# Moving the fill of the constant-one rows in the layer-1 key operand from the start-load lane to the head of the SP program

A Trainium2 kernel in raw Bass, reviewed for correctness before it was run.

## The reference

~~~python
import numpy as np
import jax
import jax.numpy as jnp
def _softmax(x, axis=-1):
    return jax.nn.softmax(x, axis=axis)
def _gelu(x):
    return jax.nn.gelu(x, approximate=True)
def _silu(x):
    return jax.nn.silu(x)
def _sigmoid(x):
    return jax.nn.sigmoid(x)
def _layernorm(x, axis=-1, eps=1e-05):
    m = jnp.mean(x, axis=axis, keepdims=True)
    v = jnp.var(x, axis=axis, keepdims=True)
    return (x - m) / jnp.sqrt(v + eps)
def _scatter_add(tgt, idx, src, axis=0):
    return tgt.at[idx].add(src)
def _segment_sum(src, seg, n):
    return jax.ops.segment_sum(src, seg, n)
kernel_name = 'mk_seq_preln_d2_jaxref_r4_024835'
def setup_inputs(seed: int=0):
    np.random.seed(seed)
    _w = jnp.asarray
    def _L0_attn_setup():
        import jax, jax.numpy as jnp
        import numpy as np
        HEADS = 8
        K_SIZE = 64
        key = jax.random.key(seed)
        k1, k2, k3, k4 = jax.random.split(key, 4)
        B, C, D = (4, 512, 256)
        return {'x': jax.random.normal(k1, (B, C, D), dtype=jnp.float32), 'Mq': jax.random.normal(k2, (D, HEADS * K_SIZE), dtype=jnp.float32) * 0.02, 'Mk': jax.random.normal(k3, (D, HEADS * K_SIZE), dtype=jnp.float32) * 0.02, 'Mv': jax.random.normal(k4, (D, 256), dtype=jnp.float32) * 0.02}
    _L0_attn_in = _L0_attn_setup()
    def _L0_ffn_setup():
        import jax, jax.numpy as jnp
        import numpy as np
        BLOCK = 16
        _GRID = jnp.array([0.0, 0.5, 1.0, 1.5, 2.0, 3.0, 4.0, 6.0], dtype=jnp.float32)
        _MID = jnp.array([0.25, 0.75, 1.25, 1.75, 2.5, 3.5, 5.0], dtype=jnp.float32)
        def fp4_quant_dequant(x):
            shape = x.shape
            xb = x.reshape(shape[:-1] + (shape[-1] // BLOCK, BLOCK))
            scale = jnp.max(jnp.abs(xb), axis=-1, keepdims=True) / 6.0
            scale = jnp.maximum(scale, jnp.float32(1e-12))
            xn = xb / scale
            idx = jnp.searchsorted(_MID, jnp.abs(xn))
            q = _GRID[idx] * jnp.sign(xn) * scale
            return q.reshape(shape)
        def fp4_linear(x, w):
            xq = fp4_quant_dequant(x)
            wq = fp4_quant_dequant(w)
            return jnp.einsum('bsk,nk->bsn', xq, wq)
        key = jax.random.key(seed)
        k1, k2, k3, k4 = jax.random.split(key, 4)
        H, I = (256, 704)
        x = jax.random.normal(k1, (4, 1024, H), dtype=jnp.float32)
        w_gate = jax.random.normal(k2, (I, H), dtype=jnp.float32) * 0.02
        w_up = jax.random.normal(k3, (I, H), dtype=jnp.float32) * 0.02
        w_down = jax.random.normal(k4, (H, I), dtype=jnp.float32) * 0.02
        return {'x': x, 'w_gate': w_gate, 'w_up': w_up, 'w_down': w_down}
    _L0_ffn_in = _L0_ffn_setup()
    def _L1_attn_setup():
        import jax, jax.numpy as jnp
        import numpy as np
        DIM = 256
        HEADS = 16
        HD = DIM // HEADS
        EPS = 1e-05
        def _ln(x, g, b):
            mu = jnp.mean(x, axis=-1, keepdims=True)
            var = jnp.var(x, axis=-1, keepdims=True)
            return (x - mu) * jax.lax.rsqrt(var + EPS) * g + b
        key = jax.random.key(seed)
        ks = jax.random.split(key, 7)
        s = 0.02
        return {'x': jax.random.normal(ks[0], (2, 512, DIM), dtype=jnp.float32), 'w_qkv': jax.random.normal(ks[1], (DIM, 3 * DIM), dtype=jnp.float32) * s, 'b_qkv': jnp.zeros((3 * DIM,), dtype=jnp.float32), 'g_q': jnp.ones((HD,), dtype=jnp.float32), 'be_q': jnp.zeros((HD,), dtype=jnp.float32), 'g_k': jnp.ones((HD,), dtype=jnp.float32), 'be_k': jnp.zeros((HD,), dtype=jnp.float32), 'w_proj': jax.random.normal(ks[2], (DIM, DIM), dtype=jnp.float32) * s, 'b_proj': jnp.zeros((DIM,), dtype=jnp.float32)}
    _L1_attn_in = _L1_attn_setup()
    def _L1_ffn_setup():
        import jax, jax.numpy as jnp
        import numpy as np
        TOP_K = 2
        EPS = 1e-06
        key = jax.random.key(seed)
        ks = jax.random.split(key, 6)
        B_, T, D = (8, 512, 256)
        E, R_ = (8, 16)
        scale = 1.0 / np.sqrt(D)
        x = jax.random.normal(ks[0], (B_, T, D), dtype=jnp.float32)
        W = jax.random.normal(ks[1], (D, D), dtype=jnp.float32) * scale
        b = jax.random.normal(ks[2], (D,), dtype=jnp.float32)
        R = jax.random.normal(ks[3], (E, D), dtype=jnp.float32) * scale
        A = jax.random.normal(ks[4], (E, R_, D), dtype=jnp.float32) * scale
        B = jax.random.normal(ks[5], (D, R_), dtype=jnp.float32)[None] * jnp.ones((E, 1, 1), jnp.float32)
        B = jax.random.normal(ks[5], (E, D, R_), dtype=jnp.float32) * (1.0 / np.sqrt(R_))
        return {'x': x, 'W': W, 'b': b, 'R': R, 'A': A, 'B': B}
    _L1_ffn_in = _L1_ffn_setup()
    _d = {'L0_attn_x': _L0_attn_in['x'], 'L0_attn_Mq': _L0_attn_in['Mq'], 'L0_attn_Mk': _L0_attn_in['Mk'], 'L0_attn_Mv': _L0_attn_in['Mv'], 'L0_ffn_w_gate': _L0_ffn_in['w_gate'], 'L0_ffn_w_up': _L0_ffn_in['w_up'], 'L0_ffn_w_down': _L0_ffn_in['w_down'], 'L1_attn_w_qkv': _L1_attn_in['w_qkv'], 'L1_attn_b_qkv': _L1_attn_in['b_qkv'], 'L1_attn_g_q': _L1_attn_in['g_q'], 'L1_attn_be_q': _L1_attn_in['be_q'], 'L1_attn_g_k': _L1_attn_in['g_k'], 'L1_attn_be_k': _L1_attn_in['be_k'], 'L1_attn_w_proj': _L1_attn_in['w_proj'], 'L1_attn_b_proj': _L1_attn_in['b_proj'], 'L1_ffn_W': _L1_ffn_in['W'], 'L1_ffn_b': _L1_ffn_in['b'], 'L1_ffn_R': _L1_ffn_in['R'], 'L1_ffn_A': _L1_ffn_in['A'], 'L1_ffn_B': _L1_ffn_in['B']}
    _x0 = _d['L0_attn_x']
    _d['L0_attn_x'] = jax.random.normal(jax.random.fold_in(jax.random.key(seed), 1), (8, 1024, 256), dtype=_x0.dtype)
    del _x0
    return _d
def reference(L0_attn_x, L0_attn_Mq, L0_attn_Mk, L0_attn_Mv, L0_ffn_w_gate, L0_ffn_w_up, L0_ffn_w_down, L1_attn_w_qkv, L1_attn_b_qkv, L1_attn_g_q, L1_attn_be_q, L1_attn_g_k, L1_attn_be_k, L1_attn_w_proj, L1_attn_b_proj, L1_ffn_W, L1_ffn_b, L1_ffn_R, L1_ffn_A, L1_ffn_B):
    def _L0_attn_ref(x, Mq, Mk, Mv):
        import jax, jax.numpy as jnp
        import numpy as np
        HEADS = 8
        K_SIZE = 64
        B, C, _ = x.shape
        H, K = (HEADS, K_SIZE)
        V = Mv.shape[1] // H
        q = (x @ Mq).reshape(B, H, C, K)
        k = (x @ Mk).reshape(B, H, C, K)
        v = (x @ Mv).reshape(B, H, C, V)
        scores = jnp.einsum('bhqk,bhck->bhqc', q, k).reshape(B * H, C, C)
        att = jax.nn.softmax(scores / jnp.sqrt(jnp.float32(K)), axis=1)
        att4 = att.reshape(B, C, H, C)
        out = jnp.einsum('bqhc,bhcd->bqhd', att4, v)
        return out.reshape(B, C, H * V)
    def _L0_ffn_ref(x, w_gate, w_up, w_down):
        import jax, jax.numpy as jnp
        import numpy as np
        BLOCK = 16
        _GRID = jnp.array([0.0, 0.5, 1.0, 1.5, 2.0, 3.0, 4.0, 6.0], dtype=jnp.float32)
        _MID = jnp.array([0.25, 0.75, 1.25, 1.75, 2.5, 3.5, 5.0], dtype=jnp.float32)
        def fp4_quant_dequant(x):
            shape = x.shape
            xb = x.reshape(shape[:-1] + (shape[-1] // BLOCK, BLOCK))
            scale = jnp.max(jnp.abs(xb), axis=-1, keepdims=True) / 6.0
            scale = jnp.maximum(scale, jnp.float32(1e-12))
            xn = xb / scale
            idx = jnp.searchsorted(_MID, jnp.abs(xn))
            q = _GRID[idx] * jnp.sign(xn) * scale
            return q.reshape(shape)
        def fp4_linear(x, w):
            xq = fp4_quant_dequant(x)
            wq = fp4_quant_dequant(w)
            return jnp.einsum('bsk,nk->bsn', xq, wq)
        gate = fp4_linear(x, w_gate)
        y = fp4_linear(x, w_up)
        h = jax.nn.silu(gate) * y
        return fp4_linear(h, w_down)
    def _L1_attn_ref(x, w_qkv, b_qkv, g_q, be_q, g_k, be_k, w_proj, b_proj):
        import jax, jax.numpy as jnp
        import numpy as np
        DIM = 256
        HEADS = 16
        HD = DIM // HEADS
        EPS = 1e-05
        def _ln(x, g, b):
            mu = jnp.mean(x, axis=-1, keepdims=True)
            var = jnp.var(x, axis=-1, keepdims=True)
            return (x - mu) * jax.lax.rsqrt(var + EPS) * g + b
        B, N, C = x.shape
        qkv = x @ w_qkv + b_qkv
        qkv = qkv.reshape(B, N, 3, HEADS, HD).transpose(2, 0, 3, 1, 4)
        q, k, v = (qkv[0], qkv[1], qkv[2])
        q = _ln(q, g_q, be_q) * HD ** (-0.5)
        k = _ln(k, g_k, be_k)
        attn = jax.nn.softmax(jnp.einsum('bhqd,bhkd->bhqk', q, k), axis=-1)
        out = jnp.einsum('bhqk,bhkd->bhqd', attn, v)
        out = out.transpose(0, 2, 1, 3).reshape(B, N, C)
        return out @ w_proj + b_proj
    def _L1_ffn_ref(x, W, b, R, A, B):
        import jax, jax.numpy as jnp
        import numpy as np
        TOP_K = 2
        EPS = 1e-06
        base_out = jnp.einsum('btd,od->bto', x, W) + b
        logits = jnp.einsum('btd,ed->bte', x, R)
        gate = jax.nn.softmax(logits, axis=-1)
        E = gate.shape[-1]
        _, idx = jax.lax.top_k(gate, TOP_K)
        mask = jax.nn.one_hot(idx, E, dtype=gate.dtype).sum(axis=-2)
        gate = gate * mask
        gate = gate / (gate.sum(axis=-1, keepdims=True) + EPS)
        h = jnp.einsum('btd,erd->bter', x, A)
        gh = gate[..., None] * h
        lora_out = jnp.einsum('bter,eor->bto', gh, B)
        return base_out + lora_out
    x = L0_attn_x
    x = x + _L0_attn_ref(_layernorm(x, axis=-1), L0_attn_Mq, L0_attn_Mk, L0_attn_Mv)
    x = x + _L0_ffn_ref(_layernorm(x, axis=-1), L0_ffn_w_gate, L0_ffn_w_up, L0_ffn_w_down)
    x = x + _L1_attn_ref(_layernorm(x, axis=-1), L1_attn_w_qkv, L1_attn_b_qkv, L1_attn_g_q, L1_attn_be_q, L1_attn_g_k, L1_attn_be_k, L1_attn_w_proj, L1_attn_b_proj)
    x = x + _L1_ffn_ref(_layernorm(x, axis=-1), L1_ffn_W, L1_ffn_b, L1_ffn_R, L1_ffn_A, L1_ffn_B)
    return x
_drawn_inputs = setup_inputs
def setup_inputs(seed=0):
    import zlib
    import numpy as np
    out = dict(_drawn_inputs(seed))
    spreads = {'L1_attn_b_qkv': (0.0, 0.1),
     'L1_attn_g_q': (1.0, 0.6),
     'L1_attn_be_q': (0.0, 0.8),
     'L1_attn_g_k': (1.0, 0.6),
     'L1_attn_be_k': (0.0, 0.8),
     'L1_attn_b_proj': (0.0, 0.1)}
    factors = {'L0_attn_Mq': 4.581, 'L0_attn_Mk': 5.292}
    for name, (base, spread) in spreads.items():
        noise = np.random.default_rng([zlib.crc32(name.encode()), seed]).standard_normal(out[name].shape)
        drawn = base * np.exp(spread * noise) if base else spread * noise
        out[name] = jnp.asarray(drawn.astype(out[name].dtype))
    for name, factor in factors.items():
        out[name] = (out[name] * factor).astype(out[name].dtype)
    return out
~~~

## The kernel before

This version passed the check below.

Parts that the change does not touch are left out, as marked.

~~~python
from collections import namedtuple
from contextlib import ExitStack
import numpy as np
import concourse.bass as bass
from concourse import mybir
F32 = mybir.dt.float32
F16 = mybir.dt.float16
I32 = mybir.dt.int32
U32 = mybir.dt.uint32
ALU = mybir.AluOpType
ACT = mybir.ActivationFunctionType
AXX = mybir.AxisListType.X
NB = 8
NT = 8
D = 256
FI = 704
FH = FI // 2
EPS = 1e-5
EXPMASK = 0x7F800000
MAGIC = 1.5 * 2.0 ** 22
NUDGE = 1.0 - 2.0 ** -23
SAFE = 60.0
WS, AS, HS = 64.0, 16.0, 16.0
# ... lines 24 to 27 left out
START = [-29.7, -18.0, -7.51, 5.11, 17.08, 29.07, 40.58, 52.72, 64]
PLACES = {
# ... lines 30 to 225 left out
    ('DVE', 'moe_M', 7, 0): (17.119, 17.119),
    ('DVE', 'moe_M', 7, 1): (32.149, 32.149),
    ('DVE', 'moe_M', 0): (),
    ('DVE', 'moe_M', 1): (),
    ('DVE', 'moe_M', 2): (),
    ('DVE', 'moe_M', 3): (),
    ('DVE', 'moe_M', 4): (),
    ('DVE', 'moe_M', 5): (),
    ('DVE', 'heads_end'): (-3.185, -0.308, -0.308, -0.308, -0.308, -0.308, -0.308, -0.308, -0.308, -0.308, -0.308, -0.308),
    ('DVE', 'heads_norm_end'): (4.493, 4.493, 10.613, 10.613, 16.668),
    ('DVE', 'heads_by_end'): (7.524, 7.543, 22.187, 22.187),
    ('DVE', 'heads_low_end'): (11.968, 11.968, 23.42, 34.801),
    ('DVE', 'outputs_end'): (59.277, 75.931),
    ('POOL', 'start_rstd'): (9.256, 9.256, 9.256, 9.256),
    ('POOL', 'attn0'): (-0.937, 2.155, 2.155, 6.122, 6.122, 6.122, 8.143, 8.143, 9.727, 12.551, 12.551, 12.551, 13.574, 16.033, 16.365, 16.365,
        18.586, 18.586, 18.586, 21.046, 21.046, 22.225, 22.225, 23.971, 23.971, 25.546, 25.96, 27.881, 28.204, 28.204, 31.644, 33.345, 35.239, 35.257,
        35.257, 35.257, 37.156, 37.156, 39.022, 39.022, 40.445, 43.074, 43.307, 44.318, 45.922, 46.681, 47.631, 49.326, 51.254, 51.254, 51.254,
        52.379, 53.519, 53.831, 56.562, 56.562, 56.562, 58.124, 60.565, 66.224, 66.224, 67.824, 67.824, 67.824),
    ('POOL', 'attn0', 0): (-2.173, 0.931, 0.931, 3.515, 3.515, 3.515, 9.86, 9.86, 9.86, 10.687, 10.687, 10.687, 10.687, 18.348, 18.348, 18.348,
        22.009, 22.009, 22.009, 25.32, 25.32, 25.32, 25.32, 25.32, 25.32, 25.554, 25.554, 25.554, 30.383, 30.383, 32.073, 34.043, 34.043, 35.68,
        36.61, 36.61, 38.672, 38.672, 39.858, 40.275, 40.275, 41.052, 42.824, 42.824, 43.343, 46.195, 46.195, 47.948, 53.272, 55.739, 55.739, 55.739,
        55.739, 55.739, 55.739, 55.739, 55.739, 59.176, 64.071, 64.071, 64.071, 64.071, 64.071, 64.071),
    ('POOL', 'attn0', 1): (-13.767, -10.406, -10.406, -8.876, -8.876, -8.876, -7.116, -5.641, -5.488, -4.372, -2.916, -1.591, 0.05, 0.05, 0.05, 0.05,
        1.741, 2.522, 5.8, 6.969, 6.969, 7.89, 7.89, 7.89, 10.032, 13.192, 13.192, 13.192, 13.192, 13.192, 13.192, 25.053, 25.053, 26.559, 27.751,
        30.939, 30.939, 30.939, 32.253, 35.489, 41.691, 41.85, 41.85, 41.85, 44.53, 49.606, 49.606, 49.606, 49.606, 52.081, 53.33, 53.33, 53.33,
        53.33, 55.234, 56.168, 59.686, 59.686, 59.686, 61.154, 61.479, 61.479, 64.926, 64.926),
    ('POOL', 'prep'): (67.935,),
    ('POOL', 'prep_weights'): (-6.229, 3.738, 3.738, 3.738, 3.738, 3.738, 3.738, 3.738, 4.77, 4.77, 4.77, 4.77, 4.77, 10.513, 10.513, 10.513, 10.513,
        15.895, 15.895, 15.895, 15.895, 20.806, 22.405, 23.943, 26.407, 26.407, 26.407, 26.407, 29.005, 29.112, 29.112, 31.383, 31.383, 31.383,
        31.976, 31.976, 35.286, 37.413, 41.416, 41.416, 41.416, 41.416, 41.416, 41.416, 43.072, 43.072, 44.764, 44.764, 46.654, 47.671, 48.222,
        51.973, 51.973, 51.973, 52.356, 57.93),
    ('POOL', 'ffn_in'): (-19.751, -10.38, -9.767, -4.07, 6.621, 16.93),
    ('POOL', 'ffn_in', 0): (-23.912, -7.2, -7.2, 0.378, 3.997, 13.87),
    ('POOL', 'ffn_in', 7): (-20.851, -10.262, -9.918, -5.654, 4.075, 13.66),
    ('POOL', 'ffn'): (7.882, 12.103, 19.336, 24.305, 34.13, 43.176, 49.738, 57.172),
    ('POOL', 'ffn', 0): (8.875, 12.911, 12.911, 14.402, 17.185, 17.185, 17.488, 21.012, 23.538, 27.418, 30.935, 31.785, 37.835, 42.902, 48.634,
        50.017),
    ('POOL', 'ffn', 7): (7.212, 12.772, 18.263, 26.461, 37.516, 41.523, 50.836, 50.836),
    ('POOL', 'spread', '0'): (21.711,),
    ('POOL', 'spread', 'H'): (-4.74,),
    ('POOL', 'spread', '0', 1): (1.551,),
    ('POOL', 'spread', 'H', 0): (-4.814,),
    ('POOL', 'spread', 'H', 7): (-8.212,),
    ('POOL', 'ln0'): (33.976, 33.976, 33.976, 33.976),
    ('POOL', 'ln0', 1): (2.672, 4.541, 5.593, 5.593),
    ('POOL', 'heads'): (-1.832, -1.832, -1.83, 4.695, 4.695, 6.595, 6.595, 9.022, 9.648, 9.648, 12.637, 12.637, 12.637, 17.043, 24.955, 24.955),
    ('POOL', 'heads', 0): (1.987, 1.987, 1.987, 6.387, 7.818, 7.818, 7.818, 7.818, 7.818, 7.818, 7.818, 7.818, 7.818, 7.818, 7.818, 7.818),
    ('POOL', 'heads_norm'): (17.929, 17.929, 17.929, 19.144, 19.144, 19.144, 23.901, 23.901, 25.325, 25.325, 26.753, 29.917, 29.917, 29.917, 34.424,
        34.424, 36.21, 36.21, 36.21, 38.294, 38.294, 38.294, 42.651, 43.512, 44.259, 44.259, 45.931, 47.492, 48.106, 48.106, 51.344, 51.344),
    ('POOL', 'heads_norm', 0): (9.848, 13.291, 13.291, 13.291, 13.291, 17.139, 19.094, 19.094, 21.142, 23.19, 23.19, 30.134, 30.134, 30.134, 31.814,
        36.573, 36.573, 36.573, 38.255, 38.255, 38.59, 40.092, 46.077, 46.077, 46.077, 46.114, 48.124, 48.124, 48.124, 48.439, 49.133, 49.133),
    ('POOL', 'attn1'): (17.97, 40.711, 40.711, 42.731, 56.849, 57.728, 58.127, 63.88),
    ('POOL', 'attn1', 6): (20.236, 36.924, 36.924, 42.252, 51.264, 51.264, 53.238, 70.891),
    ('POOL', 'attn1', 7): (33.029, 33.029, 33.029, 35.699),
    ('POOL', 'moe_rstd'): (11.995,),
    ('POOL', 'moe_rstd', 6): (15.867,),
    ('POOL', 'moe_low'): (16.247, 16.247, 16.873, 16.873),
    ('POOL', 'moe_low', 7, 0): (),
    ('POOL', 'moe_low', 7, 1): (),
    ('POOL', 'moe_low', 6): (),
    ('POOL', 'moe'): (30.426, 30.426, 33.583, 33.583, 39.249, 39.387, 41.218, 41.218),
    ('POOL', 'moe', 6): (32.519, 32.519, 32.519, 32.519, 39.801, 39.801, 39.801, 39.801),
    ('POOL', 'moe', 7, 0): (51.126, 51.126, 51.126, 51.126),
    ('POOL', 'moe', 7, 1): (35.421, 35.421, 35.421, 35.421),
    ('POOL', 'heads_end'): (12.913, 30.526, 30.526, 30.526, 31.045, 38.442, 38.442, 38.442, 38.442, 38.442, 38.442, 38.442, 38.442),
    ('SP', 'start_loads'): (66.862, 70.819, 73.295, 73.951),
    ('SP', 'ln0'): (28.916, 43.914, 63.197),
    ('SP', 'ln0', 0): (47.727,),
    ('SP', 'ln0', 1): (2.364, 2.364, 7.986),
    ('SP', 'projections'): (10.165, 12.142, 19.215, 26.848, 31.374, 40.978),
    ('SP', 'projections', 0): (8.188, 9.814, 18.659, 29.066, 38.258, 38.258),
    ('SP', 'projections', 1): (-11.791, -11.541, 8.272, 11.841, 19.89, 26.889),
    ('SP', 'prep'): (-46.043, -45.041, 12.151, 12.151, 12.151, 15.364, 15.364, 20.804, 21.755, 24.084, 35.512, 35.512, 35.512, 35.512, 44.558, 54.938,
        54.938),
    ('SP', 'ffn_in'): (-4.142, 18.034),
    ('SP', 'ffn_in', 0): (-1.176, 14.175),
    ('SP', 'ffn_in', 7): (-4.589, 28.978),
    ('SP', 'ffn'): (9.523, 13.091, 23.114, 27.274, 41.345, 41.345, 41.345, 59.21),
    ('SP', 'ffn', 0): (5.827, 16.885, 28.985, 38.453, 44.115, 44.115, 58.54, 58.54),
    ('SP', 'ffn', 7): (9.144, 16.622, 23.157, 30.171, 47.976, 47.976, 47.976, 60.168),
    ('SP', 'heads_H'): (8.345, 12.712),
    ('SP', 'heads_H', 0): (-0.315, -0.315),
    ('SP', 'heads_H', 7): (0.605, 0.605),
    ('SP', 'heads_store'): (19.959, 19.959, 19.959, 20.644, 20.644, 20.644, 20.644, 20.644),
    ('SP', 'heads_store', 0): (9.651, 18.98, 18.98, 38.147, 38.147, 38.147, 38.147, 38.147),
    ('SP', 'heads_store', 6): (14.534, 19.285, 19.285, 19.285),
    ('SP', 'heads_store', 7): (),
    ('SP', 'heads'): (29.195, 29.195, 30.489, 32.416, 39.437, 56.949, 56.949, 56.949, 56.949, 56.949),
    ('SP', 'heads', 0): (31.999, 37.678, 37.678, 37.678, 39.091, 44.598, 44.598, 48.555, 48.555),
    ('SP', 'moe_in'): (18.178, 18.178, 18.178, 18.178),
    ('SP', 'moe_in', 6): (17.268, 17.268, 22.515, 22.515),
    ('SP', 'moe_in', 7): (),
    ('SP', 'moe_A'): (66.338, 67.737),
    ('SP', 'moe_A', 6): (62.671, 66.831),
    ('SP', 'moe_A', 7): (36.543,),
    ('SP', 'moe_M'): (14.962, 18.375),
    ('SP', 'moe_M', 6): (8.545, 8.545),
    ('SP', 'moe_M', 7, 0): (9.266,),
    ('SP', 'moe_M', 7, 1): (),
    ('SP', 'moe_out'): (60.227, 63.571, 64.012, 64.012),
    ('SP', 'moe_out', 6): (63.453, 70.104, 70.104, 70.104),
    ('SP', 'moe_out', 7, 0): (45.672, 47.798),
    ('SP', 'moe_out', 7, 1): (44.301, 44.301),
    ('SP', 'heads_end'): (4.807, 16.812, 16.812, 16.812, 16.812, 16.812, 16.812),
}
def timed(engine):
    def of(lane):
        def at(*args):
            keys = [(engine, lane.__name__, *args[:n]) for n in range(len(args), -1, -1)]
            places = next((PLACES[k] for k in keys if k in PLACES), ())
            for _, place in zip(lane(*args), places, strict=True):
                yield place
        return at
    return of
def weave(*lanes):
    at = [[place, k, g] for k, g in enumerate(lanes) for place in [next(g, None)] if place is not None]
    while at:
        first = min(at, key=lambda x: x[:2])
        place = next(first[2], None)
        if place is None:
            at.remove(first)
        else:
            first[0] = place
def build(nc, a, out):
    with ExitStack() as ctx:
        def sb(name, shape, dt=F32):
            return ctx.enter_context(nc.sbuf_tensor(name, shape, dt))
        def sem(name):
            return ctx.enter_context(nc.semaphore(name))
        ident = sb("ident", [128, 128])
        mq = sb("mq", [128, 2, 2, 512], F16)
# ... lines 357 to 385 left out
        K = 1024
# ... lines 387 to 402 left out
        EA = [*(ua((34 + 4 * i) * K, [1024]) for i in range(3)), EA3[:, :]]
        EB = [ub(2 * K * i, [512]) for i in range(8)]
        oTb = ub(16 * K, [1024])
        qop = ub(20 * K, [4, 1024], F16)
        kop = ub(36 * K, [4, 1024], F16)
        xhm, xhh = ub(20 * K, [8, 256]), ub(4 * K, [8, 256])
        tqn = [[ub(at * K + 4 * K * i, [1024]) for i in range(3)] for at in (0, 20)]
# ... lines 410 to 432 left out
        gates, hid = xhb_flat[:, 0:512], xhb_flat[:, 1024:2048]
        at_ = sb("at_", [128, 2, 256])
        at_flat = at_[:].rearrange("p k n -> p (k n)")
        raw["qkv"] = xhb_flat[:, 0:1536].rearrange("p (k n) -> p k n", k=2)
        raw["proj"] = xhb_flat[:, 1536:2048].rearrange("p (k n) -> p k n", k=2)
# ... lines 438 to 450 left out
        LN = "0FHM"
# ... lines 452 to 457 left out
        pS = ctx.enter_context(nc.psum_tensor("pS", [128, 2048], F32))
        pV = ctx.enter_context(nc.psum_tensor("pV", [128, 512], F32))
        pR = ctx.enter_context(nc.psum_tensor("pR", [128, 1536], F32))
        scr = nc.dram_tensor("scr", [2, 2, 2, 256, 1024], F16, kind="Internal").ap()
        between = nc.dram_tensor("between", [2, 1024, 256], F32, kind="Internal").ap()
# ... lines 463 to 471 left out
        keys_late, zeros_in, zeros_end = sem("keys_late"), sem("zeros"), sem("zeros_end")
        keys_in, ones_in = sem("keys"), sem("ones")
        gsm, gmax, gT, ghi, glo, mrow = (sem(n) for n in ("gsm", "gmax", "gT", "ghi", "glo", "mrow"))
        stat_in = {s: sem(f"stat{s}") for s in LN}
# ... lines 476 to 487 left out
        lg_in, gate_in, ex_in, gh_in, xb1_in, xb2_in = (sem(n) for n in ("lg", "gate", "ex", "gh", "xb1", "xb2"))
        one_in = sem("one")
        raw0_in = [sem(f"raw0_{n}") for n in ("mq", "mk", "mv")]
        x_in, x0_in = ([sem(f"{n}_in{i}") for i in range(k)] for n, k in (("x", 2), ("x0", 4)))
# ... lines 492 to 502 left out
        def rows(v):
            return v.rearrange("(a n) -> a n", a=1).to_broadcast([128, v.shape[0]])
        def tiles_of(v):
            return v.rearrange("(t p) d -> p t d", p=128)
# ... lines 507 to 538 left out
        def by_norm(e, tp, t):
            v = qke[tp][:, 512 * t:512 * t + 512].rearrange("p (g d) -> p g d", d=16)
            at = 64 * (tp % 2) + 32 * t
            e.wait_ge(nr_in[tp // 2], 14)
            return e.tensor_tensor(v, v, nye[tp // 2][:, at:at + 32].unsqueeze(2).to_broadcast([128, 32, 16]), ALU.mult)
        def attn0_at(b, p):
            if b != 1 or p >= 64:
# ... lines 546 to 566 left out
        def operands(b, hg):
            return (qop, kop) if b + 1 < NB or hg < 2 else ops_end
        def group_in(b, hg):
            return (fill1[hg % 2], fill1_at(b, hg)) if b + 1 < NB or hg < 2 else (fill1_end[hg % 2], 16 * 14)
# ... lines 571 to 607 left out
        def _(e):
# ... lines 609 to 770 left out
            def general(b, hg):
# ... lines 772 to 778 left out
                if hg == 0:
                    e.wait_ge(keys_in, 384 * b + (384 if b + 1 < NB else 96))
                    e.wait_ge(ones_in, 32)
                if k == 0:
                    e.wait_ge(fin, 1)
                    e.reg_load(reg, flag[0:1, 0:1])
                with e.If_cmp(reg, 0, "IS_NE"):
# ... lines 786 to 792 left out
                    for n, h in enumerate((0, 2, 1, 3)):
                        row, o = head_at(hg, h)
                        for qc in range(8):
                            if n or qc:
                                e.wait_ge(gmax, 32 * k + 8 * n + qc)
                            for kh in range(2):
                                i = e.matmul(pS[:, 512 * kh:512 * kh + 512], q[row:row + 48, o, 128 * qc:128 * qc + 128],
                                             kk_[row:row + 48, o, 512 * kh:512 * kh + 512])
                            i.then_inc(gsm, 1)
                    e.wait_ge(gmax, 32 * k + 32)
# ... lines 803 to 807 left out
            def attn1(b):
                for n in range(67):
                    (hg, qh), c = group_at(b, n // 8), n % 8
                    if n < 64:
# ... lines 812 to 820 left out
                        for hl in range(4):
                            if n or b + 1 == NB:
                                e.wait_ge(e1_in, 256 * b + 4 * (n - 1) + hl + 1)
                            else:
                                e.wait_ge(e0_in, 64 * (b + 2) - (hl < 2))
                            row, o = head_at(hg, hl)
                            e.matmul(pS[:, 512 * hl:512 * hl + 512], kk_[row:row + 50, o, 128 * c:128 * c + 128],
                                     q[row:row + 50, o, 512 * qh:512 * qh + 512]).then_inc(s1_in, 1)
                    yield n + .6
                    if 0 < n < 65:
# ... lines 831 to 987 left out
            def prep_bias():
# ... lines 989 to 991 left out
                for k in range(2):
                    i = e.matmul(bank(u)[:, 0:256], bval[:, k:k + 1].to_broadcast([128, 128]), raw["proj"][:, k, :],
                                 start=(k == 0), stop=(k == 1))
                i.then_inc(r_full[u.bank], 1)
# ... lines 996 to 1281 left out
        def _(e):
# ... lines 1283 to 1308 left out
            def quant(done, n0, src, dst, n, tmp, scales, scale=1.0, free=(), shared=False):
# ... lines 1310 to 1312 left out
                blk = lambda v: v.rearrange("p (b s) -> p b s", s=16)
                wide = lambda v: v[:, 0:nb].unsqueeze(2).to_broadcast([128, nb, 16])
                e.tensor_reduce(am[:, 0:nb], blk(src), AXX, ALU.max, apply_absolute_value=True).then_inc(done, 1)
                yield
# ... lines 1317 to 1525 left out
            def outputs1(b):
                for n in range(8, 67):
                    if n > 8 and (n - 3) % 8 == 7:
# ... lines 1529 to 1538 left out
                        e.wait_ge(rc_in, 8 * b + k + 1)
                        to = at_[:, k % 2, :].rearrange("p (t h d) -> p t h d", t=4, h=4)
                        if b + 1 == NB and k > 3:
                            to = at_flat.rearrange("p (t g h d) -> p g t h d", t=4, g=2, h=4)[:, k % 2]
                        e.tensor_tensor(to,
                                        ar[:, :, :, 0:16], rc.unsqueeze(3).to_broadcast([128, 4, 4, 16]), ALU.mult).then_inc(r_free[u.bank], 1)
                    if (n - 1) % 8 == 7:
                        yield
# ... lines 1547 to 1583 left out
            def moe_gate(b, half_=None):
# ... lines 1585 to 1605 left out
                e.wait_ge(lg_in, 8 * b + ts[-1] + 1)
                e.tensor_tensor(ex, lg, l8[:, :, 0:1].to_broadcast([128, m, 8]), ALU.subtract).then_inc(gate_in, 1)
                yield
                e.wait_ge(ex_in, b + 1 + (half_ or 0))
# ... lines 1610 to 1617 left out
                done += 2 + 2 * m
                it = iota[:, :].unsqueeze(1).to_broadcast([128, m, 8])
                e.wait_ge(gate_in, done)
                e.tensor_tensor(w2, it, ids[:, :, 0:1].to_broadcast([128, m, 8]), ALU.is_equal).then_inc(gate_in, 1)
                e.tensor_tensor(gt, it, ids[:, :, 1:2].to_broadcast([128, m, 8]), ALU.is_equal).then_inc(gate_in, 1)
                e.wait_ge(gate_in, done + 2)
                e.tensor_tensor(gt, gt, w2, ALU.add).then_inc(gate_in, 1)
# ... lines 1625 to 1632 left out
                e.wait_ge(gate_in, done + 7)
                e.tensor_tensor(gt, gt, r8.unsqueeze(2).to_broadcast([128, m, 8]), ALU.mult).then_inc(gate_in, 1)
                yield
                hg_ = hid[:, 128 * ts[0]:128 * ts[0] + 128 * m].rearrange("p (g r) -> p g r", r=16)
# ... lines 1637 to 1640 left out
                e.wait_ge(gate_in, done + 8)
                e.tensor_tensor(hg_, hg_, g_.unsqueeze(2).to_broadcast([128, 8 * m, 16]), ALU.mult).then_inc(gh_in, 1)
                for hf in range(2) if half_ is None else (half_,):
                    yield
# ... lines 1645 to 1755 left out
            def prep_heads():
                yield
                mean = at_[:, 0, :]
                wv = raw["qkv"][:, :, 0:512].rearrange("p k (g d) -> p k g d", d=16)
                bv = bqkv[:, 0:512].rearrange("p (g d) -> p g d", d=16)
# ... lines 1761 to 1765 left out
                e.wait_ge(mean_in, 3)
                e.tensor_tensor(wv, wv, mean[:, 0:64].rearrange("p (k g) -> p k g", k=2).unsqueeze(3).to_broadcast([128, 2, 32, 16]),
                                ALU.add).then_inc(mean_in, 1)
                e.tensor_tensor(bv, bv, mean[:, 64:96].unsqueeze(2).to_broadcast([128, 32, 16]), ALU.add).then_inc(mean_in, 1)
                e.wait_ge(w_hi, 4)
                e.scalar_tensor_tensor(wproj[:, 1, :, :], raw["proj"], WS, wproj[:, 0, :, :], ALU.mult, ALU.subtract).then_inc(w_in, 1)
# ... lines 1772 to 1833 left out
        def _(e):
# ... lines 1835 to 1843 left out
            e.memset(wd[:, :, 5, :], 0.0).then_inc(const_in, 1)
            e.memset(at_[:, 1, :].bitcast(F16), 1.0).then_inc(one_in, 1)
            @timed("POOL")
            def start_rstd(b):
                for tp in range(4):
# ... lines 1849 to 1852 left out
                    e.wait_ge(rstd_in["0"], 2 * tp + 1)
                    e.tensor_tensor(rstd["0"][:, two], var["0"][:, two], half[:, 0:1].to_broadcast([128, 2]), ALU.pow).then_inc(rstd_in["0"], 1)
            @timed("POOL")
            def spread(s, b):
# ... lines 1857 to 1860 left out
                e.wait_ge(rstd_in[s], n + 1)
                e.tensor_tensor(rstd[s][:, :], var[s][:, :], half[:, 0:1].to_broadcast([128, NT]), ALU.pow).then_inc(rstd_in[s], 1)
            @timed("POOL")
            def attn0(b):
                for m in range(64):
# ... lines 1866 to 1872 left out
                    e.wait_ge(rz_in, 64 * b + m + 1)
                    e.tensor_tensor(vs[m % 4], vv[:, :, 32 * c:32 * c + 32], rz[:, c:c + 1].unsqueeze(2).to_broadcast([128, 8, 32]), ALU.mult).then_inc(vs_in, 1)
            @timed("POOL")
            def ln0(b):
# ... lines 1877 to 1885 left out
            def ffn_in(b):
                for hf in range(2):
# ... lines 1888 to 1891 left out
                    e.wait_ge(rstd_in["F"], 4 * b + 2 * hf + 1)
                    e.tensor_tensor(rstd["F"][:, at], var["F"][:, at], half[:, 0:1].to_broadcast([128, 4]), ALU.pow).then_inc(rstd_in["F"], 1)
                    if hf == 0:
                        t0, t1 = tqa
# ... lines 1896 to 1906 left out
            def ffn(b):
                for t in range(NT):
# ... lines 1909 to 1917 left out
                    pair = hlh[b > 0][t % 2]
                    row = h_[b > 0][t % 2]
                    e.tensor_tensor(pair[:, 1, 0:64], row[:, 640:FI], pair[:, 0, 640:FI], ALU.subtract)
                    e.tensor_tensor(pair[:, 1, 64:FI], row[:, 0:640], pair[:, 0, 0:640], ALU.subtract).then_inc(hlh_in, 1)
            @timed("POOL")
            def attn1(b):
                for k in range(8 if b + 1 < NB else 4):
                    hg, qh = group_at(b, k)
                    at, cols = slice(4 * qh, 4 * qh + 4), slice(64 * hg, 64 * hg + 64)
                    v = at_[:, k % 2, :].rearrange("p (t n) -> p t n", t=4)
                    u = ring["oT", b, k]
                    yield
# ... lines 1930 to 1968 left out
            def heads_norm(b):
                for tp in range(4):
# ... lines 1971 to 1989 left out
                    for t in range(2):
                        yield
                        qg = qk[:, 512 * t:512 * t + 512].rearrange("p (g d) -> p g d", d=16)
                        e.tensor_tensor(qg, qg, y[:, 32 * t:32 * t + 32].unsqueeze(2).to_broadcast([128, 32, 16]), ALU.mult).then_inc(hn_in, 1)
                    hl = hilo[tp % 2]
                    for w_ in range(2):
# ... lines 1996 to 2015 left out
            @timed("POOL")
            def moe_rstd(b, hf=None):
                yield
                ts = tiles_in(hf)
                at = slice(ts[0], ts[-1] + 1)
                e.wait_ge(stat_in["M"], 16 * b + 2 * ts[-1] + 2)
                e.tensor_scalar(var["M"][:, at], ag["M"][:, at, 1], EPS, None, ALU.add).then_inc(rstd_in["M"], 1)
                e.wait_ge(rstd_in["M"], 2 * b + 2 * (hf or 0) + 1)
                e.tensor_tensor(rstd["M"][:, at], var["M"][:, at], half[:, 0:1].to_broadcast([128, len(ts)]), ALU.pow).then_inc(rstd_in["M"], 1)
            @timed("POOL")
            def moe(b, hf=None):
                for t in tiles_in(hf):
                    yield
                    if at_end(b, hf) and t == 4:
                        e.wait_ge(lg_in, 8 * NB)
                    e.wait_ge(xh_in["M"], 8 * b + t + 1)
                    e.tensor_tensor(x2_[b][:, t, :], x2_[b][:, t, :], bmoe[:, :], ALU.add).then_inc(xb2_in, 1)
            @timed("POOL")
            def prep_weights():
                for n, (_, _, rn, cols, _) in enumerate(jobs):
                    row, to, t0, t1 = (tqw[4 * (n % 2) + i][0:rn, 0:cols] for i in range(4))
                    m = cols // 16
                    blk = lambda v: v.rearrange("p (b s) -> p b s", s=16)
                    sw, rw = (v[0:rn, 0:m].unsqueeze(2).to_broadcast([rn, m, 16]) for v in scw[n % 2])
                    yield
                    e.wait_ge(ws_in, 5 * n + 4)
                    e.tensor_tensor(blk(t0), blk(row), rw, ALU.mult).then_inc(wq_in, 1)
                    yield
                    e.wait_ge(ws_in, 5 * n + 5)
                    e.tensor_scalar(t1, t1, 1.0, MAGIC, ALU.max, ALU.mult).then_inc(wq_in, 1)
                    yield
                    e.wait_ge(wq_in, 5 * n + 2)
                    e.tensor_tensor(row, t0, t1, ALU.add).then_inc(wq_in, 1)
                    e.wait_ge(wq_in, 5 * n + 3)
                    e.tensor_tensor(t0, row, t1, ALU.subtract).then_inc(wq_in, 1)
                    yield
                    if n > 1:
                        _, _, _, before, _ = jobs[n - 2]
                        u = ring["w", n - 2, 128 * ((before - 1) // 128)]
                        e.wait_ge(r_full[u.bank], u.n)
                    e.wait_ge(wq_in, 5 * n + 4)
                    e.tensor_tensor(blk(to), blk(t0), sw, ALU.mult).then_inc(wq_in, 1)
            @timed("POOL")
            def prep():
                yield
                e.wait_ge(w_in, 11)
                e.tensor_tensor(fl[0:1, 10:12], fl[0:1, 10:12], halfp[0:1, 0:2], ALU.pow).then_inc(half_in, 1)
            def lanes_x(i):
                return [*([placed(1.4, attn1(i - 1))] if within(i - 1) else []), *([ffn_in(i), ffn(i)] if within(i) else []),
                        *([start_rstd(0)] if i < 0 else []), *([spread("0", i + 1), ln0(i + 1)] if 0 <= i and within(i + 1) else [])]
            def lanes_y(i):
                return [*([first(i + 1, attn0)] if within(i + 1) else []), *([placed(-6, prep()), placed(-6, prep_weights())] if i < 0 else []), *([v for lane in (moe_rstd, moe_low, moe) for v in second(i - 1, lane)] if within(i - 1) else []),
                        *([spread("H", i), heads(i), heads_norm(i)] if within(i) and i + 1 < NB else
                          [spread("H", i), heads_end()] if i + 1 == NB else [])]
            phases(lanes_x, lanes_y)
        @block.sync
        def _(e):
            reg = e.alloc_register("flag_sp")
            def load_x(b):
                for t in range(0, NT, 2):
                    e.dma_start(x[b % 2][:, t:t + 2, :], tiles_of(a["L0_attn_x"][b])[:, t:t + 2, :]).then_inc(x_in[b % 2], 16)
            for t, n, name in ((0, 0, "mq"), (2, 1, "mk"), (4, 2, "mv"), (6, None, None)):
                e.dma_start(x[0][:, t:t + 2, :], tiles_of(a["L0_attn_x"][0])[:, t:t + 2, :]).then_inc(x0_in[t // 2], 16)
                if name:
                    e.dma_start(raw[name], r2(a["L0_attn_M" + name[1]])).then_inc(raw0_in[n], 16)
            @timed("SP")
            def start_loads(b):
                yield
                e.wait_ge(one_in, 1)
                for row in (32, 96):
                    e.dma_start(kop[row:row + 18, :, :].rearrange("p a (c n) -> p (a c) n", n=512),
                                at_[row:row + 18, 1, :].bitcast(F16).unsqueeze(1).to_broadcast([18, 8, 512])).then_inc(ones_in, 16)
                yield
                load_x(1)
                yield
                e.dma_start(raw["qkv"], r2(a["L1_attn_w_qkv"])).then_inc(raw1_in, 16)
                e.dma_start(raw["proj"], r2(a["L1_attn_w_proj"])).then_inc(raw1_in, 16)
                e.dma_start(bqkv[:, :], rows(a["L1_attn_b_qkv"][0:512])).then_inc(raw1_in, 16)
                yield
                e.dma_start(bproj[:, :], rows(a["L1_attn_b_proj"])).then_inc(raw1_in, 16)
                for k in range(2):
                    e.dma_start(bval[:, k:k + 1], a["L1_attn_b_qkv"][512 + 128 * k:640 + 128 * k].rearrange(
                        "(p a) -> p a", a=1)).then_inc(raw1_in, 16)
                e.dma_start(bmoe[:, :], rows(a["L1_ffn_b"])).then_inc(raw1_in, 16)
                for c, name in enumerate(("g_q", "be_q", "g_k", "be_k")):
                    e.dma_start(gb[:, c:c + 1], a["L1_attn_" + name].rearrange("(a n) -> a n", a=1).to_broadcast([8, 16])).then_inc(raw1_in, 16)
                e.dma_start(small[:, 0:256], a["L1_ffn_A"].rearrange("n r d -> (n r) d")).then_inc(raw1_in, 16)
                e.dma_start(small[0:8, 256:512], a["L1_ffn_R"]).then_inc(raw1_in, 16)
            def halves(s, b, hf, xT, pairs):
                e.dma_start(half_of(xT, hf), half_of(pairs, hf), transpose=True).then_inc(tr_in[s][hf], 16)
            @timed("SP")
            def ffn_in(b):
                for hf in range(2):
                    yield
                    if b > 1:
                        u = ring["base", b - 2, 7]
                        e.wait_ge(r_full[u.bank], u.n)
                    e.wait_ge(hl_in["F"], 2 * b + hf + 1)
                    halves("F", b, hf, xT1, hlf_[b])
            @timed("SP")
            def ffn(b):
                for t in range(NT):
                    yield
                    if t > 1:
                        u = ring["dn", b, t - 2]
                        e.wait_ge(r_full[u.bank], u.n)
                    e.wait_ge(hlh_in, 8 * b + t + 1)
                    e.dma_start(hT[b > 0][t % 2], hlh[b > 0][t % 2].rearrange("p l n -> p (l n)"), transpose=True).then_inc(trh_in[t % 2], 16)
            @timed("SP")
            def moe_A(b):
                for hf in range(2 if b + 1 < NB else 1):
                    yield
                    if b + 1 < NB:
                        u = ring["gu", b + 1, 7, 1, 1]
                    else:
                        u = ring["base", b - 1, 7]
                    e.wait_ge(r_full[u.bank], u.n)
                    e.wait_ge(hl_in["A"], 8 * b + (7 + hf if b + 1 < NB else 4 + 4 * hf))
                    halves("A", b, hf, xT1, hla[b])
            @timed("SP")
            def moe_M(b, half_=None):
                for hf in range(2) if half_ is None else (half_,) if half_ == 0 else ():
                    yield
                    u = ring["proj", b, tiles_in(half_)[-1]]
                    e.wait_ge(r_full[u.bank], u.n)
                    e.wait_ge(hl_in["M"], 4 * b + 2 * hf + 2)
                    halves("M", b, hf, xT1, hlb if b + 1 < NB else hla[b])
            @timed("SP")
            def heads_H(b):
                for hf in range(2):
                    yield
                    if b:
                        u = ring["v", b - 1, 7]
                        e.wait_ge(r_full[u.bank], u.n)
                    e.wait_ge(hl_in["H"], 4 * b + 2 * hf + 2)
                    halves("H", b, hf, xT2, hlb if b + 1 < NB else hla[b])
            @timed("SP")
# ... lines 2153 to 2218 left out
            def heads_end():
# ... lines 2220 to 2223 left out
                for hf in range(2):
# ... lines 2225 to 2232 left out
                    for par in range(2):
                        for s_ in range(3):
                            at = 64 * par + 16 * s_
                            e.dma_start(kop[at:at + 16, :, cols], scr[b % 2, 1, s_ % 2, 0:128, cols].rearrange(
                                "(h p d) n -> p d h n", p=2, d=16)[par]).then_inc((keys_in, keys_late)[hf], 16)
                    if hf == 0:
# ... lines 2239 to 2251 left out
            def heads(b):
# ... lines 2253 to 2255 left out
                for tp in range(4):
                    yield
                    hl = hilo[tp % 2]
                    if b == 0 and tp == 0:
                        e.wait_ge(ones_in, 32)
                    e.wait_ge(lo1_in, 8 * b + 2 * tp + 2)
                    put(b, tp, hl)
                    yield
                    e.wait_ge(spill[tp % 2], 32 * b + 16 * (tp // 2 + 1))
                    for par in range(2):
                        for s_ in range(3):
                            at = 64 * par + 16 * s_
                            e.dma_start(kop[at:at + 16, :, 256 * tp:256 * tp + 256],
                                        scr[b % 2, 1, s_ % 2, 0:128, 256 * tp:256 * tp + 256].rearrange(
                                            "(h p d) n -> p d h n", p=2, d=16)[par]).then_inc(keys_in, 16)
# ... lines 2271 to 2276 left out
            def no_maxima(b, hg):
                for at in (48, 112):
                    e.dma_start(operands(b, hg)[0][at:at + 2, :, :].rearrange("a h (c n) -> a (h c) n", n=256),
                                wd[64:66, 1, 5, :].unsqueeze(1).to_broadcast([2, 16, 256])).then_inc(zeros_end if hg else zeros_in, 16)
            def queries(b, hg):
                o = 2 * (hg % 2)
# ... lines 2283 to 2305 left out
            def attn1(b):
                for hg in range(4):
                    yield group_step(b, hg) - .1
                    general(b, hg)
                    if hg == 0 and b + 1 == NB:
# ... lines 2311 to 2314 left out
                        for n in (2, 3):
                            for at in (48, 112):
                                e.dma_start(ops_end[1][at:at + 2, 2 * n - 4:2 * n - 2, :],
                                            kop[at:at + 2, 2 * n - 4:2 * n - 2, :]).then_inc(fill1_end[n % 2], 16)
                            queries(b, n)
                    if hg in (1, 2) and b + 1 < NB:
# ... lines 2321 to 2356 left out
_INS = ['L0_attn_x', 'L0_attn_Mq', 'L0_attn_Mk', 'L0_attn_Mv', 'L0_ffn_w_gate', 'L0_ffn_w_up', 'L0_ffn_w_down',
        'L1_attn_w_qkv', 'L1_attn_b_qkv', 'L1_attn_g_q', 'L1_attn_be_q', 'L1_attn_g_k', 'L1_attn_be_k',
        'L1_attn_w_proj', 'L1_attn_b_proj', 'L1_ffn_W', 'L1_ffn_b', 'L1_ffn_R', 'L1_ffn_A', 'L1_ffn_B']
def kernel(**inputs):
# ... lines 2361 to 2366 left out
    for name in _INS:
        v = _np.ascontiguousarray(inputs[name])
        arrays[f"in_{name}"] = v
        args[name] = nc.dram_tensor(f"in_{name}", v.shape, _mybir.dt.from_np(v.dtype), kind="ExternalInput").ap()
    out = nc.dram_tensor("out_0", (8, 1024, 256), _mybir.dt.float32, kind="ExternalOutput").ap()
# ... lines 2372 to 2375 left out
~~~

## The change

The layer-1 attention key operand `kop` needs rows of constant one beside its split keys, and two DMAs copy them from a block of ones that POOL writes into `at_[:, 1, :]`. The change issues those DMAs directly after the first input and weight loads, instead of as the first step of the `start_loads` lane near the end of the opening phase. The lane then has three steps, and its place list loses one entry to match. The aim is to get a small constant transfer out of the way and leave the end of the opening phase to the loads of batch 1 and the layer-1 weights.

~~~diff
--- before.py
+++ after.py
@@ -287,9 +287,9 @@
     ('POOL', 'moe', 6): (32.519, 32.519, 32.519, 32.519, 39.801, 39.801, 39.801, 39.801),
     ('POOL', 'moe', 7, 0): (51.126, 51.126, 51.126, 51.126),
     ('POOL', 'moe', 7, 1): (35.421, 35.421, 35.421, 35.421),
     ('POOL', 'heads_end'): (12.913, 30.526, 30.526, 30.526, 31.045, 38.442, 38.442, 38.442, 38.442, 38.442, 38.442, 38.442, 38.442),
-    ('SP', 'start_loads'): (66.862, 70.819, 73.295, 73.951),
+    ('SP', 'start_loads'): (70.819, 73.295, 73.951),
     ('SP', 'ln0'): (28.916, 43.914, 63.197),
     ('SP', 'ln0', 0): (47.727,),
     ('SP', 'ln0', 1): (2.364, 2.364, 7.986),
     ('SP', 'projections'): (10.165, 12.142, 19.215, 26.848, 31.374, 40.978),
@@ -2077,15 +2077,14 @@
             for t, n, name in ((0, 0, "mq"), (2, 1, "mk"), (4, 2, "mv"), (6, None, None)):
                 e.dma_start(x[0][:, t:t + 2, :], tiles_of(a["L0_attn_x"][0])[:, t:t + 2, :]).then_inc(x0_in[t // 2], 16)
                 if name:
                     e.dma_start(raw[name], r2(a["L0_attn_M" + name[1]])).then_inc(raw0_in[n], 16)
+            e.wait_ge(one_in, 1)
+            for row in (32, 96):
+                e.dma_start(kop[row:row + 18, :, :].rearrange("p a (c n) -> p (a c) n", n=512),
+                            at_[row:row + 18, 1, :].bitcast(F16).unsqueeze(1).to_broadcast([18, 8, 512])).then_inc(ones_in, 16)
             @timed("SP")
             def start_loads(b):
-                yield
-                e.wait_ge(one_in, 1)
-                for row in (32, 96):
-                    e.dma_start(kop[row:row + 18, :, :].rearrange("p a (c n) -> p (a c) n", n=512),
-                                at_[row:row + 18, 1, :].bitcast(F16).unsqueeze(1).to_broadcast([18, 8, 512])).then_inc(ones_in, 16)
                 yield
                 load_x(1)
                 yield
                 e.dma_start(raw["qkv"], r2(a["L1_attn_w_qkv"])).then_inc(raw1_in, 16)
~~~

## The check

The check is the build for the chip, then a run in the instruction-level simulator with its race detector on. The run must end, and the outputs must be finite and agree with the reference within bounds. The ways it can end:

A. it passes
B. a data race: two accesses to the same memory (SBUF, PSUM or DRAM) that nothing orders, a PSUM bank conflict among them
C. a semaphore race: a wait that different increments can meet, or an increment or clear that is not ordered with a wait and can change what the wait sees
D. deadlock or hang: instructions wait on each other for ever, whether the build finds the cycle, the simulator stops, or the run times out
E. NaN or inf turns up in an output or on the way
F. wrong values: finite, but they differ from the reference by more than the check allows
G. a read of memory that was never written or still holds another tile's data, or an access out of bounds
H. the build refuses the kernel: no space, an operand or instruction that the hardware rules do not allow, or a check of the builder such as low-precision accumulation
I. the chip stops the program with an error

## The review, before the run

**1. Reuse of `kop`'s bytes in the opening phase (least trust).** `kop = ub(36 * K, [4, 1024], F16)` covers 36 to 44 KiB of a shared region. The DMAs write partitions 32–49 and 96–113 of it.

Before the change, SP reached them only after its `ln0` step and the first steps of `prep`. Any wait in those earlier steps also protected the write. Now only `one_in` does, so an opening-phase buffer over these bytes would race.

- The visible views are clear: `EB` ends at 16 KiB, `oTb` at 20, `qop` at 28 and `tqn` at 32. `xhm` and `xhh` end at 28 and 12.
- The bytes cannot be loop scratch. Key loads write rows 0–47 and 64–111, so rows 48–49 and 112–113 must hold ones through every batch after a single write.
- That leaves start-only buffers, whose addresses are not shown, among them `raw["mq"]`, `raw["mk"]`, `raw["mv"]` (about 10 KiB) and the eight `tqw` tiles (about 22 KiB at 704 fp32 each). Together they take about 32 KiB and could fit below 36 KiB.
- The old ones step had no wait on the last weight jobs, only `one_in`. If `tqw` lay over `kop`, nothing shown would order the ones write against those jobs, which suggests there is no overlap. This argument is weaker for the `raw` tiles, because later SP waits could have covered those.

**2. Source block.** POOL runs `e.memset(at_[:, 1, :].bitcast(F16), 1.0).then_inc(one_in, 1)`, and SP still runs `e.wait_ge(one_in, 1)` first. The memset writes 512 fp16 values per partition, exactly the 512 that the broadcast repeats 8 times into 4096. `prep_heads` takes `at_[:, 0, :]`, the other half. The attention outputs that rewrite slot 1 come phases later, so an earlier read only widens that margin.

**3. Hang.** SP now blocks near its start on `one_in`. The loads of `x[0]`, `mq`, `mk` and `mv` are already issued above the wait. The visible POOL lines put the memset before any lane, after the `wd` memset. A cycle would need a hidden POOL wait on a later SP action, which is unlikely among constants.

**4. Semaphore counts.** Two DMAs of 16 give `ones_in` 32. PE waits for 32 at `hg == 0`. SP waits for 32 before the first key spill: `if b == 0 and tp == 0`. Each wait needs the full total, so neither can be met by a partial mix of the two DMAs. `one_in` is raised once and awaited once.

**5. Overlap with keys.** The third key split writes rows 32–47 and 96–111, which the ones also cover. A shared queue would not order the two writes. The retained `ones_in` wait in `heads` does, before `put` and the key loads. Later batches and `heads_end` follow that point on SP.

**6. Lane bookkeeping.** `timed` zips strictly. `start_loads` now yields before `load_x(1)`, before `raw["qkv"]` and before `bproj`: three yields for `(70.819, 73.295, 73.951)`. The remaining places are unchanged, so the other loads keep their order in the weave. The removed step waited only on POOL's early memset, so later loads lose no useful ordering.

**7. Shapes and legality.** The access patterns are copied unchanged: `[18, 8, 512]` on both sides, fp16, with a broadcast source only. The destination names each element once. The partition comes from dim 0, and no cast is involved.

**8. Values and unwritten reads.** The same ones reach the same rows, so numerics are unchanged. PE still waits before reading them. An ordered later overwrite would give wrong values, but it would need the same hidden overlap as item 1.

The visible lines close the source, the counts, the key overwrite and the lane length. The hidden start buffers stay a real doubt, but the persistence of the rows and the unguarded old write favour dedicated bytes.

Chances: A 0.64, B 0.25, C 0.01, D 0.03, E 0.01, F 0.03, G 0.01, H 0.01, I 0.01.

Forecast: A.

## The result

The version passed the check. It also gave the right result on a Trainium2 chip.

## Which parts matter

Each of these was run through the same check:

- the change without its part at lines 291 to 291 (from `('SP', 'start_loads'): (66.862, 70.819, 73.295, 73.951),`) of the kernel before: was refused by the build ("ValueError: zip() argument 2 is longer than argument 1 /   line 584, in phases: weave(*(placed(129.5 * i + at, lane) for i in range(-1, NB + 1) for at, lanes in ((0, lanes_x), (65.5, lanes_y)) /   line 344, in weave: place = next(first[2], None)")
- the change without its part at lines 2081 to 2087 (from `@timed("SP")`) of the kernel before: was refused by the build ("ValueError: zip() argument 2 is shorter than argument 1 /   line 584, in phases: weave(*(placed(129.5 * i + at, lane) for i in range(-1, NB + 1) for at, lanes in ((0, lanes_x), (65.5, lanes_y)) /   line 344, in weave: place = next(first[2], None)")

## Why

The move keeps every ordering that the two DMAs into `kop` need. What it drops is the SP program that used to run before them.

**Source.** POOL writes the block with `e.memset(at_[:, 1, :].bitcast(F16), 1.0).then_inc(one_in, 1)`. SP still runs `e.wait_ge(one_in, 1)` directly above the DMAs. A slot of 256 fp32 holds 512 fp16 values, and the broadcast `[18, 8, 512]` covers the 4096 values of each `kop` row. Hoisting the DMAs without this wait would have let them read `at_` before its first write (not run).

**Destination.** The write covers partitions 32–49 and 96–113. Key loads start at `at = 64 * par + 16 * s_` and are 16 rows long, so their third split hits rows 32–47 and 96–111 again. SP orders the two writes with `e.wait_ge(ones_in, 32)` under `if b == 0 and tp == 0`, ahead of `put` and the key loads. Two DMAs of 16 make 32, so the wait needs both in full. SP's program order would not replace it: the Trainium skill's page "DMA: Bandwidth & Descriptors" states that sharing a queue does not order the writes of two DMAs and that the completion semaphore does.

**Reuse of the source.** Attention outputs later rewrite slot 1 of `at_`. The first batch's key loads are issued only after `ones_in` reaches 32. They raise `keys_in` by 4 × 2 × 3 × 16 = 384, the value PE awaits in `e.wait_ge(keys_in, 384 * b + (384 if b + 1 < NB else 96))`. PE also waits for `ones_in` itself. Scores that follow these waits therefore follow the DMA's read of `at_`. The PE lines that place the call are left out.

**Hang.** SP now stops near its head until POOL's memset is done. The loads of `x[0]` and of the three raw weights are issued above the wait. The visible POOL code puts the memset ahead of its lanes. The run ended, so no hidden POOL wait closes a cycle.

**Other users of the bytes.** `kop` lies at 36 to 44 KiB of its region. The visible `ub` views below it end at 32 KiB. Rows 48–49 and 112–113 must stay ones after this single fill: the last batch still copies them with `kop[at:at + 2, 2 * n - 4:2 * n - 2, :]` for `at in (48, 112)`. An opening-phase buffer over these bytes, used while SP now writes them, would have been a race. One that wrote over those four rows later would have spoilt the ones. The pass with the race detector on, and the right values, rule out either having taken effect in this run. Where `raw["mq"]`, `raw["mk"]`, `raw["mv"]` and the `tqw` tiles lie is not shown.

**Lane length.** `timed` zips steps and places with `strict=True`. Three yields now meet `(70.819, 73.295, 73.951)`. The two runs with a part left out decide this. With the old four places the build said `zip() argument 2 is longer than argument 1`. With the old lane and three places it said `zip() argument 2 is shorter than argument 1`. The two edits need each other.

Both runs stop in the build, so neither tests the early DMA itself. A version without either wait was not run. Whether the move saves time is not shown.

## On a chip

A simulator pass leaves open how the real DMAs finish: the Trainium skill's page "DMA: Bandwidth & Descriptors" says that DMAs of one queue may land their writes out of order, so the early fill and the later key loads need a wait between them; here SP waits for `ones_in` to reach its full 32. This version also gave the right result on a Trainium2 chip, which agrees with those waits but does not probe every timing.

## The review in hindsight

The forecast was right. The step that decided it was the argument in item 1: rows 48–49 and 112–113 must hold ones through every batch, so the bytes cannot be loop scratch, and the old step itself waited on nothing but `one_in`. A stronger line was in view and went unused: the last batch reads those rows from `kop[at:at + 2, 2 * n - 4:2 * n - 2, :]`.

Item 2 has one real flaw. It closed the reuse of slot 1 with "The attention outputs that rewrite slot 1 come phases later, so an earlier read only widens that margin", which argues from time. What orders the read, as far as the printed code shows, is a chain of waits: SP's `e.wait_ge(ones_in, 32)` before the key loads, their 384 counts on `keys_in`, and PE's wait for that total, beside PE's own wait on `ones_in`.

Item 6 counted three yields for three places, and both runs with a part left out confirm that this count matters.

## What to carry to other kernels

When a DMA moves to an earlier point of an engine's program, list the waits it used to stand behind and ask which of them protected its source or its destination bytes. Then check that a wait on its full completion count still precedes the next DMA that writes the same bytes, since a shared queue does not order the two. Where a schedule table is zipped strictly with a lane's steps, a step and its entry must go together; here either edit alone was refused by the build.
